# A change to a kernel

A Trainium2 kernel in raw Bass for eight cores. Each change is traced through the code before it is run; then its result is given, and at the end why.

## The inputs

From the reference program:

~~~python
kernel_name = 'mk_early_fusion_d1_tok_img256_7d6ab7'
~~~

The reference program's inputs, by name, type and shape, before any split over the cores:

~~~text
x: float32 [4, 256, 64, 64]
txt: float32 [4, 512, 256]
L0_tok_bases: float32 [256, 3]
L0_tok_W_spline: float32 [256, 768]
L0_tok_b_spline: float32 [256]
L0_tok_W_base: float32 [256, 256]
L0_tok_b_base: float32 [256]
L0_attn_t: float32 [4]
L0_attn_w_qkv: float32 [256, 384]
L0_attn_mem_kv: float32 [2, 4, 32, 4]
L0_attn_w_out: float32 [128, 256]
L0_attn_b_out: float32 [256]
L0_attn_g_out: float32 [256]
L0_attn_g_pre: float32 [256]
L0_ffn_W_ih: float32 [1024, 256]
L0_ffn_W_hh: float32 [1024, 256]
L0_ffn_b_ih: float32 [1024]
L0_ffn_b_hh: float32 [1024]
L0_ffn_W_lin: float32 [2, 256]
L0_ffn_b_lin: float32 [2]
L0_ffn_fw_att: float32 [1, 256]
L0_ffn_bw_att: float32 [1, 256]
~~~

## The kernel

This version passes the check below. Parts that the changes do not touch are left out, as marked.

~~~python
import concourse.bass as bass
from concourse import mybir
from contextlib import ExitStack
F32 = mybir.dt.float32
F16 = mybir.dt.float16
I32 = mybir.dt.int32
ALU = mybir.AluOpType
ACT = mybir.ActivationFunctionType
AX = mybir.AxisListType
CORES = 8
P = 128
E = 256
HALVES = E // P
HEADS, DH, MEM = 4, 32, 4
NB = 3
CH = 256
TPC = CH // P
LN_EPS = 1e-5
NORM_MIN = 1e-12
ROOT_E = float(E) ** 0.5
W_SCALE = 2.0 ** 9
H_SCALE = 2.0 ** 10
GATE_SCALE = W_SCALE * H_SCALE
# ... lines 24 to 29 left out
def reach(engine, semaphore, value):
    if value > 0:
        engine.wait_ge(semaphore, value)
def token_phase(nc, keep, args):
    (x, txt, bases, w_spline, b_spline, w_base, b_base, w_qkv, mem_k, mem_v, w_out, b_out, g_out, g_pre,
     w_ih, w_hh, b_ih, b_hh) = args
    rows, xr_words, xr, hid, ident, ones = [keep[k] for k in ("rows", "xr_words", "xr", "hid", "ident", "ones")]
    wih, whh = keep["wih"], keep["whh"]
    T = x.shape[1] + txt.shape[0]
    CI, CT = x.shape[1] // CH, txt.shape[0] // CH
    C = CI + CT
    ORDER = [*range(CI, C), *range(CI)]
    WIDE = 4
    WC = WIDE * P
# ... lines 44 to 49 stand in the diff
        def sem(name):
            return ctx.enter_context(nc.semaphore(name))
        wsp = sb("wsp", [P, 2, NB, HALVES, E], F16)
        wba = sb("wba", [P, HALVES, E])
        wqkv = sb("wqkv", [P, 2, HALVES, 3 * P], F16)
        wo = sb("wo", [P, E])
        hbase = sb("hbase", [P, HALVES, NB])
        gpre = sb("gpre", [P, HALVES])
# ... lines 58 to 61 left out
        mk = sb("mk", [P, MEM])
        mv = sb("mv", [MEM, P])
        head_mask = sb("head_mask", [P, P])
        expo = sb("expo", [P, 2, TPC])
        eps2 = sb("eps2", [P, 2, TPC])
        root_expo = sb("root_expo", [P, WIDE])
        hh_bias = sb("hh_bias", [1, 8 * P])
        mem_e = sb("mem_e", [P, MEM])
        mem_eT = sb("mem_eT", [MEM, P])
# ... lines 71 to 80 stand in the diff
        cw = sb("cw", [P, E])
        cwg = sb("cwg", [P, E])
        xc = [sb(f"xc{i}", [P, HALVES, CH]) for i in range(2)]
        spl = sb("spl", [P, NB, HALVES, CH])
        spl_parts = [sb(f"spl_parts{i}", [P, 2, NB, HALVES, CH], F16) for i in range(2)]
        slu = [sb(f"slu{i}", [P, HALVES, CH]) for i in range(2)]
        un = [sb(f"un{i}", [P, TPC, E]) for i in range(2)]
        unT = sb("unT", [P, 2, HALVES * CH], F16)
        qt = [sb(f"qt{i}", [P, TPC, P]) for i in range(2)]
        ekT_both = sb("ekT_both", [P, 2, WIDE, P])
# ... lines 91 to 98 stand in the diff
        sone = [sb(f"sone{i}", [P, TPC]) for i in range(2)]
        smean = [sb(f"smean{i}", [P, TPC]) for i in range(2)]
        qmax = sb("qmax", [P, TPC * HEADS])
        qsum = sb("qsum", [P, TPC * HEADS])
        sumsq = [sb(f"sumsq{i}", [P, WIDE]) for i in range(3)]
        rn = [sb(f"rn{i}", [P, WIDE]) for i in range(2)]
        wmean = sb("wmean", [P, WIDE, 2])
        wminus = [sb(f"wminus{i}", [P, WIDE]) for i in range(2)]
        wshift = [sb(f"wshift{i}", [P, WIDE]) for i in range(2)]
        wvar = sb("wvar", [P, WIDE])
        wrstd = [sb(f"wrstd{i}", [P, WIDE]) for i in range(2)]
        bank = [ctx.enter_context(nc.psum_tensor(f"bank{i}", [P, 512], F32)) for i in range(8)]
        p_tok = bank[0:2]
        p_uT, p_k, p_q, p_v, p_qT, p_c = bank[2:8]
        p_eT = bank[0:2]
# ... lines 114 to 124 left out
        qT_all, kT_all = hid[:, 0, :], hid[:, 1, :]
        v_all = xr_words[:, 0:T].rearrange("p (t d) -> p t d", d=P)
# ... lines 127 to 135 left out
        wqkv_ready = sem("wqkv_ready")
# ... lines 137 to 145 left out
        mem_exp = sem("mem_exp")
        mem_tr = sem("mem_tr")
        mem_trs = sem("mem_trs")
        x_in = [sem("x_in0"), sem("x_in1")]
        txt_in = [sem(f"txt_in{c}") for c in range(CT)]
# ... lines 151 to 157 left out
        h_taken = sem("h_taken")
        stat_a = sem("stat_a")
        stat_b = sem("stat_b")
        roots_in = sem("roots_in")
        roots = sem("roots")
        small = sem("small")
        un_ready = sem("un_ready")
        s_ready = sem("s_ready")
        uT_psum = sem("uT_psum")
        uT_ready = sem("uT_ready")
        k_psum = sem("k_psum")
        q_psum = sem("q_psum")
        v_psum = sem("v_psum")
        k_kept = sem("k_kept")
        v_kept = sem("v_kept")
        kstep = sem("kstep")
        qstep = sem("qstep")
        qs_ready = sem("qs_ready")
        q_exp = sem("q_exp")
        qn_ready = sem("qn_ready")
        qT_psum = sem("qT_psum")
# ... lines 179 to 185 stand in the diff
        cT_psum = sem("cT_psum")
        cT_ready = sem("cT_ready")
        cw_psum = sem("cw_psum")
        cw_ready = sem("cw_ready")
        y_psum = sem("y_psum")
        sq_ready = sem("sq_ready")
        rn_step = sem("rn_step")
        rn_ready = sem("rn_ready")
# ... lines 194 to 210 left out
        PARTS = ((1, 0), (0, 0), (0, 1))
        SPLINES = (NB - 1, *range(NB - 1))
        POOL_NB = NB - 1
        def chunk(c, width=CH):
            return slice(c * width, (c + 1) * width)
        def tiles(c, per=TPC):
            return slice(c * per, (c + 1) * per)
        LSEG = T // SEGMENTS
        KSEG = WC // LSEG
        assert KSEG * LSEG == WC
        def xr_cols(part, h, j):
# ... lines 222 to 227 stand in the diff
            def load_x(k):
                reach(sp, silu_ready, k - 1)
                reach(sp, spline_ready, (k - 1) * NB)
                sp.dma_start(xc[k % 2][:], x[:, chunk(k)].rearrange("(h p) n -> p h n", p=P)).then_inc(x_in[k % 2], 16)
            sp.dma_start(hbase[:], bases).then_inc(hbase_in, 16)
            load_x(0)
            for j in SPLINES:
                sp.dma_start(wsp32[:, j], w_spline[:, j]).then_inc(wsp_in[j], 16)
            sp.dma_start(wba[:], w_base).then_inc(wba_in, 16)
            def load_text(c):
                sp.dma_start(rows[:, tiles(c), :], txt[chunk(c - CI), :].rearrange("(t p) d -> p t d", p=P))\
                    .then_inc(txt_in[c - CI], 16)
            for dst, src in ((gpre[:], g_pre), (wqkv32, w_qkv)):
                sp.dma_start(dst, src).then_inc(wqkv_in, 16)
            load_text(CI)
            for dst, src in ((bias_rows[0:1, 0, :], b_spline), (bias_rows[0:1, 1, :], b_base)):
                sp.dma_start(dst, src).then_inc(bias_rows_in, 16)
# ... lines 245 to 251 left out
            sp.wait_ge(wqkv_ready, 1)
# ... lines 253 to 255 left out
            for dst, src in ((wo, w_out), (mk, mem_k), (mv, mem_v), (bo, b_out.broadcast_to([P, E])),
                             (go, g_out.broadcast_to([P, E]))):
                sp.dma_start(dst[:], src).then_inc(weights_in, 16)
# ... lines 259 to 266 left out
        def _(pool):
            pool.memset(expo[:, 0, :], -0.5).then_inc(consts, 1)
            pool.memset(expo[:, 1, :], 0.5).then_inc(consts, 1)
            pool.memset(eps2[:, 0, :], LN_EPS).then_inc(consts, 1)
            pool.memset(eps2[:, 1, :], 0.0).then_inc(consts, 1)
            pool.memset(ident[:], 0.0).then_inc(consts, 1)
            pool.memset(ones[:], 1.0).then_inc(consts, 1)
            pool.memset(head_mask[:], 0.0).then_inc(consts, 1)
            pool.memset(root_expo[:], -0.5).then_inc(consts, 1)
            pool.memset(w_row[:], W_SCALE).then_inc(consts, 1)
# ... lines 277 to 284 left out
            def last_feature_out(k):
                pool.wait_ge(lstm_in, 4 * 16)
                w = staged[:, 1, k].rearrange("p m c -> p (m c)")
                pool.tensor_tensor(w, w, wlast, ALU.subtract).then_inc(last_out, 1)
                if k == 0:
                    pool.tensor_tensor(gate_bias, gate_bias, hh_bias[:], ALU.add).then_inc(bias_sum, 1)
            STEPS = 6
            SPLIT = 2 * HALVES * STEPS
            def split_step(n):
                w, k, step = n // (HALVES * STEPS), n // STEPS % HALVES, n % STEPS
                dst, src = (whh, wih)[w], staged[:, w, k]
                half = slice(4 * (1 - step % 2), 4 * (2 - step % 2))
                if n == 0:
                    pool.wait_ge(whh_in, 16)
                if n == HALVES * STEPS:
                    pool.wait_ge(bias_in, 16)
                reach(pool, parts, n)
                if step == 0:
                    ins = pool.tensor_scalar(src[:, 1::4, :], src[:, 1::4, :], 0.5, None, ALU.mult)
                elif step <= 2:
                    ins = pool.tensor_scalar(src[:, half], src[:, half], W_SCALE, None, ALU.mult)
                elif step <= 4:
                    ins = pool.tensor_copy(dst[:, 0, k, half], src[:, half])
                else:
                    ins = pool.tensor_tensor(dst[:, 1, k], src, dst[:, 0, k], ALU.subtract)
                ins.then_inc(parts, 1)
            def splines_low(k):
                reach(pool, tok_psum, k - 1)
                for n, j in enumerate(SPLINES):
                    if n > 0:
                        pool.wait_ge(spline_ready, k * NB + n + 1)
                        pool.tensor_tensor(spl_parts[k % 2][:, 1, j], spl[:, j], spl_parts[k % 2][:, 0, j], ALU.subtract)\
                            .then_inc(low_pool, 1)
            pool.wait_ge(consts, 11 + HEADS)
            pool.wait_ge(wba_in, 16)
            pool.tensor_scalar(wba[:], wba[:], 0.5 * W_SCALE, None, ALU.mult).then_inc(wba_ready, 1)
# ... lines 321 to 342 stand in the diff
            pool.wait_ge(parts, SPLIT)
            for i in range(2):
                pool.memset(wun[i][:, :, E - 1:E], 1.0).then_inc(pad_set, 1)
            pool.memset(xr[:, :, :, 0:LSEG, 0:1], 0.0).then_inc(pad_set, 1)
            for j in range(-2, N):
                if j >= 0:
                    pool.wait_ge(wvar_ready, j + 1)
                    reach(pool, wun_ready, j - 1)
                    pool.tensor_tensor(wrstd[j % 2][:], wvar[:], root_expo[:], ALU.pow).then_inc(wrstd_ready, 1)
                    pool.wait_ge(wrstd_ready, j + 1)
                    pool.tensor_tensor(wshift[j % 2][:], wminus[j % 2][:], wrstd[j % 2][:], ALU.mult).then_inc(wshift_ready, 1)
                if j + 2 < N:
# ... lines 355 to 360 left out
                    pool.tensor_tensor(rn[k % 2][:], sumsq[k % 3][:], root_expo[:], ALU.pow).then_inc(rn_ready, 1)
        @block.scalar
        def _(act):
            def rows_high(c):
                act.wait_ge(uT_psum, c + 1)
                reach(act, v_psum, c)
                act.activation(unT[:, 0], p_uT[:], ACT.Copy).then_inc(uhi_ready, 1)
            def splines(k, c):
# ... lines 369 to 371 left out
                act.activation(slu[k % 2][:], xc[k % 2][:], ACT.Tanh, scale=0.5).then_inc(tanh_ready, 1)
                for n, j in enumerate(SPLINES):
                    reach(act, *((spl_low, k) if n == 0 else (low_pool, k * POOL_NB)))
                    for h in range(HALVES):
                        for dst in (spl[:, j, h, :], spl_parts[k % 2][:, 0, j, h, :]):
                            ins = act.activation(dst, xc[k % 2][:, h, :], ACT.Tanh, scale=hbase[:, h, j:j + 1])
                    ins.then_inc(spline_ready, 1)
                    if n == 0 and c >= 0:
                        rows_high(c)
            act.wait_ge(hbase_ready, 1)
            splines(0, -1)
            act.wait_ge(gpre_ready, 1)
            for h in range(HALVES):
                act.activation(wqkv32[:, h, :], wqkv32[:, h, :], ACT.Copy, scale=gpre[:, h:h + 1]).then_inc(wqkv_step, 1)
            act.wait_ge(wqkv_step, HALVES)
            act.activation(wqkv[:, 0], wqkv32, ACT.Copy).then_inc(wqkv_step, 1)
# ... lines 388 to 423 stand in the diff
            act.wait_ge(pad_set, 3)
            for j in range(-AHEAD, N + 1):
                if 0 <= j < N:
                    act.wait_ge(wshift_ready, j + 1)
                    act.wait_ge(wrstd_ready, j + 1)
                    reach(act, wT_psum, j - 1)
                    for t in range(WIDE):
                        ins = act.activation(wun[j % 2][:, t, 0:E - 1], rows[:, j * WIDE + t, 0:E - 1], ACT.Identity,
                                             bias=wshift[j % 2][:, t:t + 1], scale=wrstd[j % 2][:, t:t + 1])
                    ins.then_inc(wun_ready, 1)
                k = j + AHEAD
                if k < N:
                    act.wait_ge(y_psum, k + 1)
                    reach(act, rn_ready, k - 2)
                    reach(act, sq_ready, k)
                    for t in range(WIDE):
                        ins = act.activation(squares[:, t, :], p_y[t // 2][:, chunk(t % 2, E)], ACT.Square,
                                             accum_out=sumsq[k % 3][:, t:t + 1])
                    ins.then_inc(sq_ready, 1)
                if j >= 1:
                    act.wait_ge(wT_psum, j)
                    for h in range(HALVES):
                        ins = act.activation(xr_cols(0, h, j - 1), by_segment(p_wT[(j - 1) % 2][h]), ACT.Copy, scale=H_SCALE)
                    ins.then_inc(xhi_ready, 1)
        @block.tensor
        def _(pe):
            pe.wait_ge(consts, 11 + HEADS)
            def tokens(k, t):
# ... lines 452 to 458 left out
                for j, h, wp, sp in products:
# ... lines 460 to 463 left out
                    if t == 0 and k == 0 and (j, h, wp, sp) == (SPLINES[1], 0, *PARTS[0]):
                        pe.wait_ge(wsp_ready, NB)
                    if t == 0 and h == 0 and j != SPLINES[0]:
                        if (wp, sp) == PARTS[0]:
                            pe.wait_ge(spline_ready, k * NB + SPLINES.index(j) + 1)
                        elif (wp, sp) == PARTS[2]:
                            pe.wait_ge(low_pool, k * POOL_NB + SPLINES.index(j))
                    mm = pe.matmul(out, spl_parts[k % 2][:, sp, j, h, tok], wsp[:, wp, j, h, :], start=False,
                                   stop=((j, h, wp, sp) == products[-1]))
                return mm
            def turned_queries(c):
                pe.wait_ge(qn_ready, c + 1)
                reach(pe, qT_ready, c)
# ... lines 477 to 496 stand in the diff
                        for j in range(NB):
                            for h in range(HALVES):
                                pe.matmul(p_c[:, 0:E], ones16[:], wsp[:, wp, j, h, :],
                                          start=(wp == 1 and j == 0 and h == 0), stop=False)
                    for r in range(2):
                        mm = pe.matmul(p_c[:, 0:E], w_row[:], bias_rows[0:1, r, :], start=False, stop=(r == 1))
# ... lines 503 to 552 stand in the diff
            pe.wait_ge(cT_ready, 1)
            pe.matmul(p_c[:, P:P + E], cT[:], wo[:], start=True, stop=True).then_inc(cw_psum, 1)
            pe.wait_ge(cw_ready, 1)
            pe.wait_ge(qT_ready, C)
            def out_rows(j, mat, dst, taken, done):
                reach(pe, taken, j)
                for t in range(WIDE):
                    mm = pe.matmul(dst[t // 2][:, chunk(t % 2, E)], qT_all[:, j * WC + t * P:j * WC + (t + 1) * P],
                                   mat[:], start=True, stop=True)
                mm.then_inc(done, 1)
# ... lines 563 to 565 left out
            for j in range(1 - AHEAD, N + 1):
# ... lines 567 to 570 left out
                if j >= 1:
# ... lines 572 to 574 left out
                    for h in range(HALVES):
                        for t in range(WIDE):
                            mm = pe.transpose(p_wT[c % 2][h][:, chunk(t, P)], wun[c % 2][:, t, h * P:(h + 1) * P],
                                              ident[:])
                    mm.then_inc(wT_psum, 1)
        @block.vector
        def _(dve):
            G = TPC * HEADS
            dve.wait_ge(hbase_in, 16)
            dve.tensor_scalar(hbase[:], hbase[:], 0.5, None, ALU.mult).then_inc(hbase_ready, 1)
            def spline_weights(n):
# ... lines 586 to 593 left out
                dve.tensor_tensor(wsp[:, 1, j], wsp32[:, j], wsp[:, 0, j], ALU.subtract).then_inc(wsp_ready, 1)
# ... lines 595 to 607 left out
            dve.tensor_scalar(gpre[:], gpre[:], W_SCALE, None, ALU.mult).then_inc(gpre_ready, 1)
            dve.wait_ge(consts, 11 + HEADS)
            def take(k):
                if k == 0:
                    dve.wait_ge(bias_psum, 1)
                    dve.tensor_scalar(tok_bias[:], p_c[:, 0:E], 1.0 / W_SCALE, None, ALU.mult).then_inc(tok_bias_ready, 1)
                    dve.wait_ge(tok_bias_ready, 1)
                dve.wait_ge(tok_psum, k + 1)
                dve.scalar_tensor_tensor(rows[:, tiles(k), :], p_tok[k % 2][:].rearrange("p (t e) -> p t e", e=E),
                                         1.0 / W_SCALE, tok_bias[:].unsqueeze(1).broadcast_to([P, TPC, E]), ALU.mult,
                                         ALU.add).then_inc(h_taken, 1)
            def rows_low(c):
                dve.wait_ge(uhi_ready, c + 1)
                dve.tensor_tensor(unT[:, 1], p_uT[:], unT[:, 0], ALU.subtract).then_inc(uT_ready, 1)
            def queries(d, q3, qt3):
                dve.wait_ge(q_psum, d + 1)
                dve.tensor_reduce(qmax[:], q3, AX.X, ALU.max).then_inc(qstep, 1)
                dve.wait_ge(qstep, 3 * d + 1)
                reach(dve, qT_psum, d - 1)
                dve.tensor_tensor(qt3, q3, qmax[:].unsqueeze(2).broadcast_to([P, G, DH]), ALU.subtract)\
                    .then_inc(qs_ready, 1)
# ... lines 629 to 690 stand in the diff
                if i < CI:
                    image_parts(i)
                if i == 4:
                    dve.wait_ge(weights_in, 16 * 5)
                    dve.tensor_reduce(kmx[:, C:C + 1], mk[:], AX.X, ALU.max).then_inc(kstep, 1)
                    dve.tensor_scalar(go[:], go[:], ROOT_E, None, ALU.mult)
# ... lines 697 to 715 stand in the diff
            dve.wait_ge(cw_ready, 1)
            dve.tensor_tensor(cwg[:], cw[:], go[:], ALU.mult).then_inc(cwg_ready, 1)
            def xlo(j, h):
                dve.wait_ge(xhi_ready, j + 1)
                return dve.scalar_tensor_tensor(xr_cols(1, h, j), by_segment(p_wT[j % 2][h]), H_SCALE, xr_cols(0, h, j), ALU.mult,
                                                ALU.subtract)
            for j in range(N + 3):
                if j < N:
                    dve.wait_ge(rn_ready, j + 1)
                    dve.wait_ge(yg_psum, j + 1)
                    for t in range(WIDE):
                        row = rows[:, j * WIDE + t, :]
                        ins = dve.scalar_tensor_tensor(row, p_yg[t // 2][:, chunk(t % 2, E)], rn[j % 2][:, t:t + 1], row,
                                                       ALU.mult, ALU.add)
                    ins.then_inc(h1_ready, 1)
                if j >= 3:
                    xlo(j - 3, 0)
                if j < N:
                    dve.wait_ge(h1_ready, j + 1)
                    for t in range(WIDE):
                        dve.bn_stats(stats[:, t, :], rows[:, j * WIDE + t, :]).then_inc(wstat_a, 1)
                if j >= 3:
                    xlo(j - 3, 1).then_inc(xlo_ready, 1)
                if j < N:
                    dve.wait_ge(wstat_a, (j + 1) * WIDE)
                    for t in range(WIDE):
                        dve.bn_aggr(wmean[:, t, :], stats[:, t, :]).then_inc(wstat_b, 1)
                    dve.wait_ge(wstat_b, (j + 1) * WIDE)
# ... lines 744 to 746 left out
                    dve.tensor_scalar(wvar[:], wmean[:, :, 1], LN_EPS, None, ALU.add).then_inc(wvar_ready, 1)
def scan_phase(nc, keep, w_lin, b_lin, fw, bw, out, T):
    xr, hid, ones, rows, ident = [keep[k] for k in ("xr", "hid", "ones", "rows", "ident")]
# ... lines 750 to 752 left out
    S, L = SEGMENTS, T // SEGMENTS
# ... lines 754 to 759 left out
    with ExitStack() as ctx:
        def sb(name, shape, dt=F32):
            return ctx.enter_context(nc.sbuf_tensor(name, shape, dt))
        def sem(name):
            return ctx.enter_context(nc.semaphore(name))
# ... lines 765 to 777 left out
        N = T // OUT
        TILES = OUT // P
        AHEAD = 3
# ... lines 781 to 857 left out
        PARTS = ((1, 0), (0, 0), (0, 1))
# ... lines 859 to 861 left out
        def _(pool):
# ... lines 863 to 865 left out
            pool.tensor_tensor(wd1[:], wlin[:, :, 1], wlin[:, :, 0], ALU.subtract).then_inc(small_ready, 1)
            pool.tensor_tensor(margin[:], blin[:, 0:1], blin[:, 1:2], ALU.subtract).then_inc(small_ready, 1)
            pool.tensor_scalar(nfw[:], fwt[:], -1.0, None, ALU.mult).then_inc(small_ready, 1)
# ... lines 869 to 892 left out
        def _(sp):
# ... lines 894 to 900 left out
        def _(act):
# ... lines 902 to 905 left out
            def gate_fo(h, s, k, n):
                return act.activation(fo[:, h, :, 0:n, 1], gates(s, h, 1)[:, :, k, 0:n], ACT.Sigmoid,
                                      scale=1.0 / GATE_SCALE)
# ... lines 909 to 1190 left out
def build(nc, x, txt, bases, w_spline, b_spline, w_base, b_base, w_qkv, mem_k, mem_v, w_out, b_out, g_out, g_pre,
          w_ih, w_hh, b_ih, b_hh, w_lin, b_lin, fw, bw, out):
    T = x.shape[1] + txt.shape[0]
    L = T // SEGMENTS
    with ExitStack() as ctx:
        def sb(name, shape, dt=F32):
            return ctx.enter_context(nc.sbuf_tensor(name, shape, dt))
        xr_words = sb("xr_words", [P, HALVES * (L + 1) * COLS_X])
        keep = {
            "rows": sb("rows", [P, T // P, E]),
# ... lines 1201 to 1203 left out
            "ident": sb("ident", [P, P]),
# ... lines 1205 to 1216 left out
def layout(inputs):
    import numpy as np
    a = {k: np.asarray(v) for k, v in inputs.items()}
    B, C = a["x"].shape[0], a["x"].shape[1]
# ... lines 1221 to 1262 left out
    for core in range(CORES):
# ... lines 1264 to 1269 left out
def kernel(**inputs):
# ... lines 1271 to 1274 left out
    T = maps[0]["x"].shape[1] + maps[0]["txt"].shape[0]
# ... lines 1276 to 1283 left out
~~~

## The check

Each version is built for the chip and then run in the instruction-level simulator with its race detector on. The run must end, and the outputs must be finite and agree with the reference within bounds. A version can fail by a data race, a semaphore race, a deadlock, NaN or inf, wrong values, a read of memory that it has not written, or a refusal by the build. The simulator fills memory that was never written with NaN and refuses most reads of bytes that still belong to an earlier tile.

## Change 1, to the kernel above

~~~diff
--- before.py
+++ after.py
@@ -44,6 +44,11 @@
     N = T // WC
     AHEAD = 3
     assert N * WC == T
+    EARLY = N - 2
+    BLOCKS = [N - 1, *range(N - 1)]
+    FIRST = EARLY * WC // CH
+    COPIES = "ssvsvsvvv"
+    assert CT * CH == WC and len(COPIES) == N
     with ExitStack() as ctx:
         def sb(name, shape, dt=F32):
             return ctx.enter_context(nc.sbuf_tensor(name, shape, dt))
@@ -71,10 +76,13 @@
         w_row = sb("w_row", [1, P])
         ones16 = sb("ones16", [P, P], F16)
         kmx = sb("kmx", [P, C + 1])
-        kmax = sb("kmax", [P, 1])
-        kneg = sb("kneg", [P, 1])
+        kmax = sb("kmax", [P, 2])
+        kneg = sb("kneg", [P, 2])
         zparts = sb("zparts", [P, N + 1])
-        zsum = sb("zsum", [P, 1])
+        zsum = sb("zsum", [P, 2])
+        ztot = sb("ztot", [P, 1])
+        fade = sb("fade", [P, 1])
+        csum = sb("csum", [P, P])
         zinv = sb("zinv", [P, 1])
         cnorm = sb("cnorm", [P, P])
         cT = sb("cT", [P, P])
@@ -91,8 +99,8 @@
         ekT = [ekT_both[:, 0], ekT_both[:, 1]]
         stats = sb("stats", [P, WIDE, 6])
         mvar = sb("mvar", [P, WIDE, 2])
-        vroot = sb("vroot", [P, 2, TPC])
-        proot = sb("proot", [P, 2, TPC])
+        vroot = [sb(f"vroot{i}", [P, 2, TPC]) for i in range(2)]
+        proot = [sb(f"proot{i}", [P, 2, TPC]) for i in range(2)]
         nrm = sb("nrm", [P, TPC])
         rnrm = sb("rnrm", [P, TPC])
         scl = sb("scl", [P, TPC])
@@ -179,7 +187,12 @@
         qT_ready = sem("qT_ready")
         ek_ready = sem("ek_ready")
         e_psum = sem("e_psum")
-        eT_ready = sem("eT_ready")
+        eT_act = sem("eT_act")
+        eT_dve = sem("eT_dve")
+        kneg_early = sem("kneg_early")
+        fade_ready = sem("fade_ready")
+        csum_ready = sem("csum_ready")
+        early_psum = sem("early_psum")
         c_psum = sem("c_psum")
         zstep = sem("zstep")
         cn_ready = sem("cn_ready")
@@ -222,6 +235,12 @@
             return xr[:, part, h, 0:LSEG, 1 + j * KSEG:1 + (j + 1) * KSEG]
         def by_segment(p_w):
             return p_w[:].rearrange("p (k l) -> p l k", l=LSEG)
+        def slot(c):
+            return 1 if c == C - 1 else 0
+        def slots(c):
+            return slice(slot(c) * TPC, (slot(c) + 1) * TPC)
+        def copied(n):
+            return (eT_act if COPIES[n] == "s" else eT_dve), COPIES[:n + 1].count(COPIES[n])
         block = ctx.enter_context(nc.Block())
         @block.sync
         def _(sp):
@@ -321,22 +340,31 @@
             pool.wait_ge(wba_ready, 1)
             splines_low(0)
             split = 0
-            for i in range(C):
+            def norm_powers(c):
+                pool.wait_ge(roots_in, c + 1)
+                pool.tensor_tensor(proot[slot(c)][:], vroot[slot(c)][:], expo[:], ALU.pow).then_inc(roots, 1)
+            def residual_rows(c):
+                pool.wait_ge(un_ready, c + 1)
+                for t in range(TPC):
+                    row = rows[:, ORDER[c] * TPC + t, :]
+                    pool.tensor_scalar(row, row, sone[c % 2][:, t:t + 1], smean[c % 2][:, t:t + 1], ALU.mult, ALU.add)\
+                        .then_inc(s_ready, 1)
+            for i in range(C - 2):
                 if 1 <= i < CI:
                     splines_low(i)
-                pool.wait_ge(roots_in, i + 1)
-                pool.tensor_tensor(proot[:], vroot[:], expo[:], ALU.pow).then_inc(roots, 1)
-                pool.wait_ge(un_ready, i + 1)
-                for t in range(TPC):
-                    row = rows[:, ORDER[i] * TPC + t, :]
-                    pool.tensor_scalar(row, row, sone[i % 2][:, t:t + 1], smean[i % 2][:, t:t + 1], ALU.mult, ALU.add)\
-                        .then_inc(s_ready, 1)
+                norm_powers(i)
+                residual_rows(i)
                 if 2 <= i < 2 + HALVES:
                     last_feature_out(i - 2)
                 elif i >= 2 + HALVES:
-                    for _ in range(1 if i < CI else 2):
-                        split_step(split)
-                        split += 1
+                    split_step(split)
+                    split += 1
+            norm_powers(C - 2)
+            norm_powers(C - 1)
+            residual_rows(C - 2)
+            split_step(split)
+            residual_rows(C - 1)
+            split += 1
             for n in range(split, SPLIT):
                 split_step(n)
             pool.wait_ge(c_psum, 1)
@@ -388,36 +416,65 @@
             def keys(c):
                 act.wait_ge(k_psum, c + 1)
                 act.activation(kT_all[:, chunk(ORDER[c])], p_k[:, 0:CH], ACT.Copy, scale=1.0 / W_SCALE).then_inc(k_kept, 1)
-            def keys_exp(j):
-                act.activation(kT_all[:, chunk(j, WC)], kT_all[:, chunk(j, WC)], ACT.Exp, bias=kneg[:, 0:1],
-                               accum_out=zparts[:, j:j + 1]).then_inc(ek_ready, 1)
+            def values(c):
+                act.wait_ge(v_psum, c + 1)
+                act.activation(v_all[:, tiles(ORDER[c]), :].rearrange("p t d -> p (t d)"), p_v[:, 0:CH], ACT.Copy,
+                               scale=1.0 / W_SCALE).then_inc(v_kept, 1)
+            def queries_exp(c):
+                act.wait_ge(qs_ready, c + 1)
+                act.activation(qt[c % 2][:], qt[c % 2][:], ACT.Exp, scale=1.0 / W_SCALE).then_inc(q_exp, 1)
+            def keys_exp(n):
+                late = int(n >= EARLY)
+                act.activation(kT_all[:, chunk(BLOCKS[n], WC)], kT_all[:, chunk(BLOCKS[n], WC)], ACT.Exp,
+                               bias=kneg[:, late:late + 1], accum_out=zparts[:, n:n + 1]).then_inc(ek_ready, 1)
+            def keys_copied(n):
+                act.wait_ge(e_psum, n + 1)
+                act.activation(ekT[n % 2].rearrange("p t d -> p (t d)"), p_eT[n % 2][:], ACT.Copy).then_inc(eT_act, 1)
             def queries_kept(c):
                 act.wait_ge(qT_psum, c + 1)
                 act.activation(qT_all[:, chunk(ORDER[c])], p_qT[:, 0:CH], ACT.Copy).then_inc(qT_ready, 1)
-            for i in range(1, C + 2):
-                if i - 2 == C - 1:
-                    keys(C - 1)
-                    act.wait_ge(kstep, C + 3)
-                    act.activation(mem_e[:], mk[:], ACT.Exp, bias=kneg[:, 0:1], accum_out=zparts[:, N:N + 1])\
-                        .then_inc(mem_exp, 1)
-                    keys_exp(0)
+            for i in range(1, C - 1):
                 if i >= 3:
                     queries_kept(i - 3)
-                if 0 <= i - 2 < C:
-                    c = i - 2
-                    if c < C - 1:
-                        keys(c)
-                    act.wait_ge(v_psum, c + 1)
-                    act.activation(v_all[:, tiles(ORDER[c]), :].rearrange("p t d -> p (t d)"), p_v[:, 0:CH], ACT.Copy,
-                                   scale=1.0 / W_SCALE).then_inc(v_kept, 1)
-                    act.wait_ge(qs_ready, c + 1)
-                    act.activation(qt[c % 2][:], qt[c % 2][:], ACT.Exp, scale=1.0 / W_SCALE).then_inc(q_exp, 1)
+                if i >= 2:
+                    keys(i - 2)
+                    values(i - 2)
+                    queries_exp(i - 2)
                 if i < CI:
                     splines(i, i - 1)
-                elif i - 1 < C:
+                else:
                     rows_high(i - 1)
-            for j in range(1, N):
-                keys_exp(j)
+            act.wait_ge(kneg_early, 2)
+            keys_exp(0)
+            keys_exp(1)
+            keys_exp(2)
+            keys(C - 3)
+            values(C - 3)
+            keys_copied(0)
+            queries_kept(C - 4)
+            keys_exp(3)
+            rows_high(C - 2)
+            queries_exp(C - 3)
+            keys_copied(1)
+            keys_exp(4)
+            keys_exp(5)
+            keys(C - 2)
+            rows_high(C - 1)
+            values(C - 2)
+            queries_kept(C - 3)
+            queries_exp(C - 2)
+            keys_copied(3)
+            keys_exp(6)
+            keys(C - 1)
+            values(C - 1)
+            queries_kept(C - 2)
+            keys_copied(5)
+            act.wait_ge(kstep, C + 3)
+            keys_exp(7)
+            keys_exp(8)
+            act.activation(mem_e[:], mk[:], ACT.Exp, bias=kneg[:, 1:2], accum_out=zparts[:, N:N + 1]).then_inc(mem_exp, 1)
+            act.activation(fade[:], kmax[:, 0:1], ACT.Exp, bias=kneg[:, 1:2]).then_inc(fade_ready, 1)
+            queries_exp(C - 1)
             queries_kept(C - 1)
             act.wait_ge(cT_psum, 1)
             act.activation(cT[:], p_c[:, 0:P], ACT.Copy).then_inc(cT_ready, 1)
@@ -477,20 +534,60 @@
                 for t in range(TPC):
                     mm = pe.transpose(p_qT[:, chunk(t, P)], qt[c % 2][:, t, :], ident[:])
                 mm.then_inc(qT_psum, 1)
-            for i in range(C + 1):
+            def turned_rows(c):
+                pe.wait_ge(un_ready, c + 1)
+                for h in range(HALVES):
+                    for t in range(TPC):
+                        mm = pe.transpose(p_uT[:, h * CH + t * P:h * CH + (t + 1) * P],
+                                          un[c % 2][:, t, h * P:(h + 1) * P], ident[:])
+                mm.then_inc(uT_psum, 1)
+            def keys_queries_values(c):
+                pe.wait_ge(uT_ready, c + 1)
+                if c == 0:
+                    pe.wait_ge(wqkv_ready, 1)
+                reach(pe, k_kept, c)
+                for h in range(HALVES):
+                    for wp, up in PARTS:
+                        mm = pe.matmul(p_k[:, 0:CH], wqkv[:, wp, h, P:2 * P], unT[:, up, chunk(h)],
+                                       start=(h == 0 and (wp, up) == PARTS[0]), stop=(h == 1 and (wp, up) == PARTS[2]))
+                mm.then_inc(k_psum, 1)
+                for part, dst, taken, done in ((0, p_q, qs_ready, q_psum), (2, p_v, v_kept, v_psum)):
+                    reach(pe, taken, c)
+                    for t in range(TPC):
+                        for h in range(HALVES):
+                            for wp, up in PARTS:
+                                mm = pe.matmul(dst[:, chunk(t, P)], unT[:, up, h * CH + t * P:h * CH + (t + 1) * P],
+                                               wqkv[:, wp, h, part * P:(part + 1) * P],
+                                               start=(h == 0 and (wp, up) == PARTS[0]),
+                                               stop=(h == 1 and (wp, up) == PARTS[2]))
+                    mm.then_inc(done, 1)
+            def turned_keys(n):
+                pe.wait_ge(ek_ready, n + 1)
+                if n < 2:
+                    pe.wait_ge(h_taken, CI - 1 + n)
+                for t in range(WIDE):
+                    mm = pe.transpose(p_eT[n % 2][:, chunk(t, P)], kT_all[:, BLOCKS[n] * WC + t * P:BLOCKS[n] * WC + (t + 1) * P],
+                                      ident[:])
+                mm.then_inc(e_psum, 1)
+            def context(n):
+                pe.wait_ge(*copied(n))
+                late = n >= EARLY
+                if n == EARLY:
+                    pe.wait_ge(k_kept, C)
+                pe.wait_ge(v_kept, C if late else FIRST)
+                for t in range(WIDE):
+                    mm = pe.matmul((p_k if late else p_c)[:, 0:P], ekT[n % 2][:, t, :], v_all[:, BLOCKS[n] * WIDE + t, :],
+                                   start=(n in (0, EARLY) and t == 0), stop=(n in (EARLY - 1, N - 1) and t == WIDE - 1))
+                return mm
+            for i in range(C - 1):
                 k = i - 1
                 if 0 <= k < CI:
                     reach(pe, h_taken, k - 1)
                     if k == 0:
                         pe.wait_ge(wba_ready, 1)
                     tokens(k, 0)
-                if 0 <= i - 1 < C:
-                    pe.wait_ge(un_ready, i)
-                    for h in range(HALVES):
-                        for t in range(TPC):
-                            mm = pe.transpose(p_uT[:, h * CH + t * P:h * CH + (t + 1) * P],
-                                              un[(i - 1) % 2][:, t, h * P:(h + 1) * P], ident[:])
-                    mm.then_inc(uT_psum, 1)
+                if i >= 1:
+                    turned_rows(i - 1)
                 if k == 0:
                     pe.wait_ge(bias_rows_in, 2 * 16)
                     for wp in (1, 0):
@@ -503,50 +600,39 @@
                     mm.then_inc(bias_psum, 1)
                 if 0 <= k < CI:
                     tokens(k, 1).then_inc(tok_psum, 1)
-                if 0 <= i - 1 < C:
-                    pe.wait_ge(uT_ready, i)
-                    if i == 1:
-                        pe.wait_ge(wqkv_ready, 1)
-                    reach(pe, k_kept, i - 1)
-                    for h in range(HALVES):
-                        for wp, up in PARTS:
-                            mm = pe.matmul(p_k[:, 0:CH], wqkv[:, wp, h, P:2 * P], unT[:, up, chunk(h)],
-                                           start=(h == 0 and (wp, up) == PARTS[0]), stop=(h == 1 and (wp, up) == PARTS[2]))
-                    mm.then_inc(k_psum, 1)
-                    for part, dst, taken, done in ((0, p_q, qs_ready, q_psum), (2, p_v, v_kept, v_psum)):
-                        reach(pe, taken, i - 1)
-                        for t in range(TPC):
-                            for h in range(HALVES):
-                                for wp, up in PARTS:
-                                    mm = pe.matmul(dst[:, chunk(t, P)], unT[:, up, h * CH + t * P:h * CH + (t + 1) * P],
-                                                   wqkv[:, wp, h, part * P:(part + 1) * P],
-                                                   start=(h == 0 and (wp, up) == PARTS[0]),
-                                                   stop=(h == 1 and (wp, up) == PARTS[2]))
-                        mm.then_inc(done, 1)
+                if i >= 1:
+                    keys_queries_values(i - 1)
                 if i >= 2:
                     turned_queries(i - 2)
-            pe.wait_ge(h_taken, CI)
+            turned_keys(0)
+            turned_keys(1)
+            turned_rows(C - 2)
+            context(0)
+            turned_keys(2)
+            keys_queries_values(C - 2)
+            turned_rows(C - 1)
+            turned_queries(C - 3)
+            context(1)
+            turned_keys(3)
+            context(2)
+            turned_keys(4)
+            keys_queries_values(C - 1)
+            turned_queries(C - 2)
+            context(3)
+            turned_keys(5)
+            context(4)
+            turned_keys(6)
+            context(5)
+            context(6).then_inc(early_psum, 1)
             pe.wait_ge(uT_ready, C)
             pe.wait_ge(mem_exp, 1)
             pe.transpose(p_mem[0:MEM, 0:P], mem_e[:], ident[:]).then_inc(mem_tr, 1)
-            pe.wait_ge(v_kept, C)
-            for j in range(N + 1):
-                if j < N:
-                    pe.wait_ge(ek_ready, j + 1)
-                    reach(pe, eT_ready, j - 1)
-                    for t in range(WIDE):
-                        mm = pe.transpose(p_eT[j % 2][:, chunk(t, P)], kT_all[:, j * WC + t * P:j * WC + (t + 1) * P],
-                                          ident[:])
-                    mm.then_inc(e_psum, 1)
-                if j == 0:
-                    pe.wait_ge(mem_trs, 1)
-                    pe.matmul(p_c[:, 0:P], mem_eT[:], mv[:], start=True, stop=False)
-                else:
-                    pe.wait_ge(eT_ready, j)
-                    for t in range(WIDE):
-                        mm = pe.matmul(p_c[:, 0:P], ekT[(j - 1) % 2][:, t, :], v_all[:, (j - 1) * WIDE + t, :],
-                                       start=False, stop=(j == N and t == WIDE - 1))
-            mm.then_inc(c_psum, 1)
+            turned_keys(7)
+            turned_keys(8)
+            context(7)
+            pe.wait_ge(mem_trs, 1)
+            pe.matmul(p_k[:, 0:P], mem_eT[:], mv[:], start=False, stop=False)
+            context(8).then_inc(c_psum, 1)
             turned_queries(C - 1)
             pe.wait_ge(cn_ready, 1)
             pe.transpose(p_c[:, 0:P], cnorm[:], ident[:]).then_inc(cT_psum, 1)
@@ -629,62 +715,69 @@
             def keys_max(d):
                 dve.wait_ge(k_kept, d + 1)
                 dve.tensor_reduce(kmx[:, d:d + 1], kT_all[:, chunk(ORDER[d])], AX.X, ALU.max).then_inc(kstep, 1)
-            for i in range(1, C + 2):
+            def row_stats(c):
+                here = rows[:, tiles(ORDER[c]), :]
+                if c < CT:
+                    dve.wait_ge(txt_in[c], 16)
+                else:
+                    dve.wait_ge(h_taken, c - CT + 1)
+                for t in range(TPC):
+                    dve.bn_stats(stats[:, slot(c) * TPC + t, :], here[:, t, :]).then_inc(stat_a, 1)
+                dve.wait_ge(stat_a, (c + 1) * TPC)
+                for t in range(TPC):
+                    dve.bn_aggr(mvar[:, slot(c) * TPC + t, :], stats[:, slot(c) * TPC + t, :]).then_inc(stat_b, 1)
+                dve.wait_ge(stat_b, (c + 1) * TPC)
+                dve.tensor_tensor(vroot[slot(c)][:], mvar[:, slots(c), 1].unsqueeze(1).broadcast_to([P, 2, TPC]), eps2[:],
+                                  ALU.add).then_inc(roots_in, 1)
+            def normed_rows(c):
+                here = rows[:, tiles(ORDER[c]), :]
+                root = proot[slot(c)]
+                dve.wait_ge(roots, c + 1)
+                dve.tensor_tensor(nrm[:], root[:, 0, :], root[:, 1, :], ALU.mult).then_inc(small, 1)
+                reach(dve, s_ready, (c - 1) * TPC)
+                dve.tensor_scalar(sone[c % 2][:], root[:, 0, :], 1.0, None, ALU.add).then_inc(small, 1)
+                dve.wait_ge(small, c * 6 + 1)
+                dve.tensor_scalar(nrm[:], nrm[:], NORM_MIN / ROOT_E, None, ALU.max).then_inc(small, 1)
+                dve.scalar_tensor_tensor(smean[c % 2][:], mvar[:, slots(c), 0], -1.0, root[:, 0, :], ALU.mult,
+                                         ALU.mult).then_inc(small, 1)
+                dve.wait_ge(small, c * 6 + 3)
+                dve.reciprocal(rnrm[:], nrm[:]).then_inc(small, 1)
+                dve.wait_ge(small, c * 6 + 5)
+                dve.tensor_tensor(scl[:], rnrm[:], root[:, 0, :], ALU.mult).then_inc(small, 1)
+                dve.wait_ge(small, c * 6 + 6)
+                reach(dve, uT_psum, c - 1)
+                for t in range(TPC):
+                    ins = dve.tensor_scalar(un[c % 2][:, t, :], here[:, t, :], mvar[:, slot(c) * TPC + t, 0:1],
+                                            scl[:, t:t + 1], ALU.subtract, ALU.mult)
+                ins.then_inc(un_ready, 1)
+            q3 = p_q[:, 0:CH].rearrange("p (g d) -> p g d", d=DH)
+            def qt3(d):
+                return qt[d % 2][:].rearrange("p t (g d) -> p (t g) d", d=DH)
+            def queries_share(d):
+                dve.wait_ge(q_exp, d + 1)
+                dve.tensor_reduce(qsum[:], qt3(d), AX.X, ALU.add).then_inc(qstep, 1)
+                dve.wait_ge(qstep, 3 * d + 2)
+                dve.reciprocal(qsum[:], qsum[:]).then_inc(qstep, 1)
+                dve.wait_ge(qstep, 3 * d + 3)
+                dve.tensor_tensor(qt3(d), qt3(d), qsum[:].unsqueeze(2).broadcast_to([P, G, DH]), ALU.mult)\
+                    .then_inc(qn_ready, 1)
+            def keys_copied(n):
+                dve.wait_ge(e_psum, n + 1)
+                dve.tensor_copy(ekT[n % 2].rearrange("p t d -> p (t d)"), p_eT[n % 2][:]).then_inc(eT_dve, 1)
+            for i in range(1, C - 1):
                 c = i - 1
-                if 0 <= c < C:
-                    here = rows[:, tiles(ORDER[c]), :]
-                    if c < CT:
-                        dve.wait_ge(txt_in[c], 16)
-                    else:
-                        dve.wait_ge(h_taken, c - CT + 1)
-                    for t in range(TPC):
-                        dve.bn_stats(stats[:, t, :], here[:, t, :]).then_inc(stat_a, 1)
-                    dve.wait_ge(stat_a, (c + 1) * TPC)
-                    for t in range(TPC):
-                        dve.bn_aggr(mvar[:, t, :], stats[:, t, :]).then_inc(stat_b, 1)
-                    dve.wait_ge(stat_b, (c + 1) * TPC)
-                    dve.tensor_tensor(vroot[:], mvar[:, 0:TPC, 1].unsqueeze(1).broadcast_to([P, 2, TPC]), eps2[:],
-                                      ALU.add).then_inc(roots_in, 1)
+                row_stats(c)
                 d = i - 2
-                q3 = p_q[:, 0:CH].rearrange("p (g d) -> p g d", d=DH)
-                qt3 = qt[d % 2][:].rearrange("p t (g d) -> p (t g) d", d=DH)
-                if 0 <= d < C - 1:
-                    queries(d, q3, qt3)
+                if d >= 0:
+                    queries(d, q3, qt3(d))
                     keys_max(d)
-                elif d == C - 1:
-                    keys_max(d)
-                    dve.wait_ge(kstep, C + 1)
-                    dve.tensor_reduce(kmax[:], kmx[:], AX.X, ALU.max).then_inc(kstep, 1)
-                    dve.wait_ge(kstep, C + 2)
-                    dve.tensor_scalar(kneg[:], kmax[:], -1.0, None, ALU.mult).then_inc(kstep, 1)
-                    queries(d, q3, qt3)
-                if 0 <= c < C:
-                    dve.wait_ge(roots, c + 1)
-                    dve.tensor_tensor(nrm[:], proot[:, 0, :], proot[:, 1, :], ALU.mult).then_inc(small, 1)
-                    reach(dve, s_ready, (c - 1) * TPC)
-                    dve.tensor_scalar(sone[c % 2][:], proot[:, 0, :], 1.0, None, ALU.add).then_inc(small, 1)
-                    dve.wait_ge(small, c * 6 + 1)
-                    dve.tensor_scalar(nrm[:], nrm[:], NORM_MIN / ROOT_E, None, ALU.max).then_inc(small, 1)
-                    dve.scalar_tensor_tensor(smean[c % 2][:], mvar[:, 0:TPC, 0], -1.0, proot[:, 0, :], ALU.mult,
-                                             ALU.mult).then_inc(small, 1)
-                    dve.wait_ge(small, c * 6 + 3)
-                    dve.reciprocal(rnrm[:], nrm[:]).then_inc(small, 1)
-                    dve.wait_ge(small, c * 6 + 5)
-                    dve.tensor_tensor(scl[:], rnrm[:], proot[:, 0, :], ALU.mult).then_inc(small, 1)
-                    dve.wait_ge(small, c * 6 + 6)
-                    reach(dve, uT_psum, c - 1)
-                    for t in range(TPC):
-                        ins = dve.tensor_scalar(un[c % 2][:, t, :], here[:, t, :], mvar[:, t, 0:1], scl[:, t:t + 1],
-                                                ALU.subtract, ALU.mult)
-                    ins.then_inc(un_ready, 1)
-                if 0 <= d < C:
-                    dve.wait_ge(q_exp, d + 1)
-                    dve.tensor_reduce(qsum[:], qt3, AX.X, ALU.add).then_inc(qstep, 1)
-                    dve.wait_ge(qstep, 3 * d + 2)
-                    dve.reciprocal(qsum[:], qsum[:]).then_inc(qstep, 1)
-                    dve.wait_ge(qstep, 3 * d + 3)
-                    dve.tensor_tensor(qt3, qt3, qsum[:].unsqueeze(2).broadcast_to([P, G, DH]), ALU.mult)\
-                        .then_inc(qn_ready, 1)
+                if d == FIRST:
+                    dve.tensor_reduce(kmax[:, 0:1], kmx[:, 0:FIRST], AX.X, ALU.max).then_inc(kneg_early, 1)
+                    dve.wait_ge(kneg_early, 1)
+                    dve.tensor_scalar(kneg[:, 0:1], kmax[:, 0:1], -1.0, None, ALU.mult).then_inc(kneg_early, 1)
+                normed_rows(c)
+                if d >= 0:
+                    queries_share(d)
                 if i == 1:
                     dve.wait_ge(wqkv_step, HALVES + 1)
                     dve.tensor_tensor(wqkv[:, 1], wqkv32, wqkv[:, 0], ALU.subtract).then_inc(wqkv_ready, 1)
@@ -697,19 +790,51 @@
                     dve.tensor_scalar(bo[:], bo[:], 1.0 / HEADS, None, ALU.mult)
                 if CT <= i < C:
                     take(i - CT)
-                if 0 <= c < C:
-                    rows_low(c)
+                rows_low(c)
+            row_stats(C - 2)
+            take(CI - 1)
+            row_stats(C - 1)
+            normed_rows(C - 2)
+            queries(C - 3, q3, qt3(C - 3))
+            keys_max(C - 3)
+            rows_low(C - 2)
+            normed_rows(C - 1)
+            queries_share(C - 3)
+            keys_copied(2)
+            queries(C - 2, q3, qt3(C - 2))
+            rows_low(C - 1)
+            keys_copied(4)
+            keys_max(C - 2)
+            queries_share(C - 2)
+            keys_max(C - 1)
+            dve.wait_ge(kstep, C + 1)
+            dve.tensor_reduce(kmax[:, 1:2], kmx[:], AX.X, ALU.max).then_inc(kstep, 1)
+            dve.wait_ge(kstep, C + 2)
+            dve.tensor_scalar(kneg[:, 1:2], kmax[:, 1:2], -1.0, None, ALU.mult).then_inc(kstep, 1)
+            queries(C - 1, q3, qt3(C - 1))
+            keys_copied(6)
             dve.wait_ge(mem_tr, 1)
             dve.tensor_copy(mem_eT[:], p_mem[0:MEM, 0:P]).then_inc(mem_trs, 1)
-            for j in range(N):
-                dve.wait_ge(e_psum, j + 1)
-                dve.tensor_copy(ekT[j % 2].rearrange("p t d -> p (t d)"), p_eT[j % 2][:]).then_inc(eT_ready, 1)
-            dve.tensor_reduce(zsum[:], zparts[:], AX.X, ALU.add).then_inc(zstep, 1)
-            dve.wait_ge(zstep, 1)
-            dve.reciprocal(zinv[:], zsum[:]).then_inc(zstep, 1)
+            keys_copied(7)
+            keys_copied(8)
+            queries_share(C - 1)
+            dve.wait_ge(ek_ready, N)
+            dve.wait_ge(mem_exp, 1)
+            dve.tensor_reduce(zsum[:, 0:1], zparts[:, 0:EARLY], AX.X, ALU.add).then_inc(zstep, 1)
+            dve.tensor_reduce(zsum[:, 1:2], zparts[:, EARLY:N + 1], AX.X, ALU.add).then_inc(zstep, 1)
             dve.wait_ge(zstep, 2)
+            dve.wait_ge(fade_ready, 1)
+            dve.scalar_tensor_tensor(ztot[:], zsum[:, 0:1], fade[:, 0:1], zsum[:, 1:2], ALU.mult, ALU.add)\
+                .then_inc(zstep, 1)
+            dve.wait_ge(zstep, 3)
+            dve.reciprocal(zinv[:], ztot[:]).then_inc(zstep, 1)
+            dve.wait_ge(zstep, 4)
+            dve.wait_ge(early_psum, 1)
+            dve.tensor_scalar(csum[:], p_c[:, 0:P], fade[:, 0:1], None, ALU.mult).then_inc(csum_ready, 1)
             dve.wait_ge(c_psum, 1)
-            dve.scalar_tensor_tensor(cnorm[:], p_c[:, 0:P], zinv[:, 0:1], head_mask[:], ALU.mult, ALU.mult)\
+            dve.tensor_tensor(csum[:], csum[:], p_k[:, 0:P], ALU.add).then_inc(csum_ready, 1)
+            dve.wait_ge(csum_ready, 2)
+            dve.scalar_tensor_tensor(cnorm[:], csum[:], zinv[:, 0:1], head_mask[:], ALU.mult, ALU.mult)\
                 .then_inc(cn_ready, 1)
             dve.wait_ge(cw_psum, 1)
             dve.tensor_tensor(cw[:], p_c[:, P:P + E], bo[:], ALU.add).then_inc(cw_ready, 1)
~~~

### Trace

1. Hunks in order.
   - Constants EARLY, BLOCKS, FIRST and COPIES.
   - SBUF: kmax, kneg and zsum gain a column; new ztot, fade and csum; vroot and proot are doubled.
   - Semaphores: eT_ready splits into eT_act and eT_dve; new kneg_early, fade_ready, csum_ready and early_psum.
   - Helpers slot, slots and copied.
   - Pool: its last two chunks are unrolled.
   - ACT: keys_exp runs early on seven blocks, and ACT makes four of the p_eT copies.
   - PE: turned_keys and context are interleaved into the tail. The early context goes to p_c (bank7), the late one to p_k (bank3).
   - DVE: tail unrolled, new fade and csum merge.

2. Numbers. `len(COPIES) == N` gives N = 9, so T = 4608. CT*CH = 512 gives CT = 2, with C = 18 and CI = 16. EARLY = 7, FIRST = 14, BLOCKS = [8,0,...,7]. Block position n holds c = 2n and 2n+1, because ORDER puts the text tiles first. Positions 0..6 use c 0..13, which matches FIRST. The `kmx[:, 0:FIRST]` range is therefore right.

3. Early maximum. It is taken at d = 14, i = 16, inside range(1, 17). Is kmx[:,13] finished? keys_max(13) ran at i = 15, and DVE later waited on `small` and `qstep` increments of its own later instructions. VectorE's queue is strict FIFO, so that write is done. keys_max(14) writes column 14, outside the read. kneg_early reaches 1, is waited on, then reaches 2, and ACT waits for 2. Closed.

4. In-place exp on kT_all. For n = 0..6, `act.wait_ge(kneg_early, 2)` follows keys_max(13), which waited k_kept 14, so both the ACT write and the DVE read are over. For n = 7 and 8 ACT waits kstep 21. The increments are 18 keys_max, 1 for mk, 1 kmax and 1 kneg, which is 21. Closed.

5. Doubled roots. row_stats(16) uses slot 0 after normed_rows(15) waited roots 16. row_stats(17) uses slot 1, stats indices 2..3 of WIDE = 4. Pool's norm_powers(16) and (17) write different proot tiles. sone[1] for c = 17 waits s_ready 32, which is residual_rows(15). un[1] waits uT_psum 16, which is turned_rows(15). Pool split steps are 12 in the loop, one more, then range(13, 24), in order. Closed.

6. p_eT over p_tok. turned_keys(0) waits h_taken 15, which is take(14), the last reader of bank0. turned_keys(1) waits 16, which is take(15) on bank1. Later turns: TK2 follows context(0), TK3 follows context(1), TK4 follows 2, TK5 follows 3, TK6 follows 4, and TK7 and TK8 follow 5 and 6. Each context waited for its copy, so p_eT is free. The copies wait e_psum n+1, so ekT[n%2] is free as well, since matmuls complete in program order. `copied` gives act 1,2 for n = 0,1; dve 1 for 2; act 3; dve 2; act 4; dve 3,4,5. ACT copies 0,1,3,5 and DVE copies 2,4,6,7,8. The counts agree.

7. Does the tail deadlock?
   - PE TR16 needs un_ready 17. DVE gives it after take(15), which needs tok_psum 16, already issued in PE's loop.
   - KQV16 needs uT_ready 17, k_kept 16, qs_ready 16 and v_kept 16. ACT keys(15) and values(15) precede copied(0), while rows_high(16) needs only TR16 and v_psum 16.
   - TR17 needs normed_rows(17), which needs roots 18 and s_ready 32, both reachable.
   - TQ15 needs queries_share(15) and queries_kept(14).
   - DVE copied(2) needs TK2, already before KQV16.
   - KQV17 needs rows_high(17), keys(16), values(16) and queries(16). None waits on KQV17.
   - TQ16 needs queries_exp(16), behind queries_kept(15), which is met by TQ15. DVE copied(4) needs TK4, before KQV17.
   - Context(5) needs ACT copied(5), behind queries_kept(16), which needs TQ16, earlier on PE. Context(6) needs DVE copied(6), behind keys_max(17) and queries(17), which need KQV17.
   - mem_exp needs only kstep 21. TQ17 needs queries_share(17), whose q_exp 18 comes before queries_kept(17).
   No cycle.

8. Accumulation in PSUM. Context(0), t = 0 starts bank7 and context(6) stops it; no other matmul uses p_c between. Context(7) waits k_kept 18, so ACT has read p_k. It starts bank3, the memory matmul adds with start=False, and context(8) stops it. Each bank has one open group. p_mem is defined in lines left out; its uT_ready wait stands, and DVE copies mem_eT before copy 7, which context(7) waits for, so even bank3 would be safe. v_kept 14 covers early values and 18 the late ones.

9. Algebra. fade = exp(kmax_early - kmax_all), per key feature, which is the partition of the context. It multiplies both the zparts[0:7] sum and p_c; zparts[7:10] and p_k are added. Memory uses kneg column 1. The result is mathematically the same softmax, and fade is at most 1.

10. The merge on DVE. zstep 1 and 2 precede ztot, which waits 2; the reciprocal waits 3; then zstep 4. Next:
    `dve.tensor_scalar(csum[:], p_c[:, 0:P], fade[:, 0:1], ...).then_inc(csum_ready, 1)`
    `dve.wait_ge(c_psum, 1)`
    `dve.tensor_tensor(csum[:], csum[:], p_k[:, 0:P], ALU.add).then_inc(csum_ready, 1)`.
    The second instruction reads all of csum just written by the first. Which wait covers it? c_psum comes from context(8) on PE, whose waits are eT_dve 5, k_kept, v_kept and, ahead of it, mem_trs. All of those DVE increments precede the csum write, so c_psum can already be 1 beforehand. `csum_ready` is waited on only at 2, after the add. No wait for 1 exists.

11. Does FIFO issue close it? The Trainium skill's VectorE page ("VectorE: DVE Perf Modes") says the drain between DVE instructions does not make a same-engine read after write safe: the tail of a just written tile was read stale without a semaphore. Neighbouring steps carry such waits (nrm with `small`, qsum with `qstep`, zsum with `zstep`). No such wait stands here, so the pair is unordered on every schedule.

12. Remaining places. The final cnorm reads csum after csum_ready 2 and zinv after zstep 4. PE rewrites p_c only after cn_ready. The add takes one PSUM input and one SBUF input, which is legal. SBUF growth is about half a KiB plus small columns; the full total cannot be formed from the printed lines.

13. Weighing. The schedule, banks and values hold. One fault stands: csum written and read back by consecutive VectorE instructions with no wait on the first. It does not depend on timing, so the race detector is expected to report it before the outputs are compared.

Verdict before the run: it fails with a data race (chance of passing: 9 in 100).

### Result

The version failed with a data race.

~~~text
RaceCondition: Single-core race (core 0)
READ(csum) without proper synchronization with prior op WRITE(csum) which is DVE instruction #439, but this READ is only synchronized with DVE instructions through #438.
Prior Instruction I-3806 : DVE TensorScalarPtr wait:S[early_psum]>=1 out=[dt.float32@csum_set:[[128, 128], [1, 128]]] in=[dt.float32@bank7_set:[[512, 128], [1, 128]], dt.float32@fade_set:[[1, 128], [1, 1]]] op0=AluOpType.mult reverse0=False op1=AluOpType.bypass reverse1=False apply_transpose=False is_tensor_scalar_addr=False is_scalar_tensor_tensor=False is_tensor_tensor_scan=False negate_second_output=False  update:S[csum_ready]++1
Current Instruction I-3808 : DVE TensorTensor wait:S[c_psum]>=1 out=[dt.float32@csum_set:[[128, 128], [1, 128]]] in=[dt.float32@csum_set:[[128, 128], [1, 128]], dt.float32@bank3_set:[[512, 128], [1, 128]]] op=AluOpType.add  update:S[csum_ready]++1
~~~

## Trying a fix

Step 10 found this fault: I-3806 is the fade multiply that writes csum (DVE #439), and I-3808 is the add that waits only on c_psum, hence "through #438". The add needs csum_ready at 1, which that write already supplies. No other printed pair lacks its wait.

~~~diff
--- before.py
+++ after.py
@@ -833,4 +833,5 @@
             dve.tensor_scalar(csum[:], p_c[:, 0:P], fade[:, 0:1], None, ALU.mult).then_inc(csum_ready, 1)
             dve.wait_ge(c_psum, 1)
+            dve.wait_ge(csum_ready, 1)
             dve.tensor_tensor(csum[:], csum[:], p_k[:, 0:P], ALU.add).then_inc(csum_ready, 1)
             dve.wait_ge(csum_ready, 2)
~~~

The multiply alone brings csum_ready to 1, so the add starts after its write; the add brings the count to 2, which the cnorm line still awaits. No deadlock arises, because the multiply needs only early_psum, fade_ready and earlier work. No space or count changes. The remaining risk is a fault that the first report hid, in the later phases or in left-out lines such as the definition of p_mem; the printed tail recounts cleanly. Chance of passing: 90 in 100.

The patched version passed the check.

The pass confirms that the wait cures the reported race and that nothing hidden behind it trips the check; the patched version was not run on a chip. The patch orders only the multiply before the add and keeps the whole change. It gives up only the add's freedom to start before the multiply completes. The forecast's doubt about left-out lines such as p_mem's definition is settled for the simulator.

## Why change 1 failed

The Trainium skill's page "VectorE: DVE Perf Modes" decides the case: the drain between DVE instructions does not make a same-engine read after write safe. Before the change there was no such pair, since one `scalar_tensor_tensor` read p_c after c_psum and wrote cnorm directly.

The order is not guaranteed on a chip either: that page reports the tail of a just written tile read stale by the next DVE op. The add here reads csum from its first column, and whether this [P, 128] pair would show a stale read is not run.

The trace in hindsight. The forecast was right, and steps 10 and 11 decided it. Recounted, N = 9, C = 18, kstep 21, the copy counts (ACT 4, DVE 5) and the split-step total of 24 hold. A detail of step 10 is false: it lists k_kept among the waits of context(8), but `if n == EARLY` places that wait in context(7), earlier on PE. ACT supplies that count, so the conclusion is unchanged. The pass of the patched version, which differs by one wait, settles for the simulator the doubts on deadlock, bank reuse, accumulation, the fade algebra and space. Step 8 touched p_mem, whose definition is left out, but closed it by the copy order. Step 11 says that the pair is unordered on every schedule, which holds.

To carry over: when a change splits one VectorE step into two that pass a buffer, check that the reader waits for the writer's own increment or for that of a later VectorE compute instruction, or that an explicit drain stands between the two; without such a drain, a wait on another engine's semaphore helps only if that engine's count depends on one of these increments.
